# Two-phase GroupNorm + convolution megakernel in raw Bass: block-banded 13x13 depthwise conv, then windowed 3x3 binarised conv

A Trainium2 kernel in raw Bass, reviewed for correctness before it was run.

## The reference

~~~python
import numpy as np
import jax
import jax.numpy as jnp
def _softmax(x, axis=-1):
    return jax.nn.softmax(x, axis=axis)
def _gelu(x):
    return jax.nn.gelu(x, approximate=True)
def _silu(x):
    return jax.nn.silu(x)
def _sigmoid(x):
    return jax.nn.sigmoid(x)
def _layernorm(x, axis=-1, eps=1e-5):
    m = jnp.mean(x, axis=axis, keepdims=True)
    v = jnp.var(x, axis=axis, keepdims=True)
    return (x - m) / jnp.sqrt(v + eps)
def _scatter_add(tgt, idx, src, axis=0):
    return tgt.at[idx].add(src)
def _segment_sum(src, seg, n):
    return jax.ops.segment_sum(src, seg, n)
kernel_name = 'mk_conv_preact_d2_conv_nchw8_758457'
def setup_inputs(seed: int = 0):
    np.random.seed(seed)
    _w = jnp.asarray
    def _rec_inputs():
        import jax
        import jax.numpy as jnp
        _gk = jax.random.key(seed)
        x = 1.508e-05 + 1 * jax.random.normal(jax.random.fold_in(_gk, 1), (8, 8, 1024, 1024), jnp.float32)
        return x
    x = _rec_inputs()
    def _L0_conv_setup():
        import jax, jax.numpy as jnp
        from jax import lax
        import numpy as np
        K = 13
        SIGMA = 6.0
        C = 8
        PAD = K // 2
        def _scipy_gaussian_kernel_2d(kernel_size: int, sigma: float) -> np.ndarray:
            radius = int(4.0 * sigma + 0.5)
            x = np.arange(-radius, radius + 1, dtype=np.float64)
            g1d = np.exp(-0.5 / (sigma * sigma) * x * x)
            g1d /= g1d.sum()
            delta = np.zeros(kernel_size, dtype=np.float64)
            delta[kernel_size // 2] = 1.0
            padded = np.pad(delta, radius, mode='symmetric')
            k1d = np.convolve(padded, g1d, mode='valid')
            k2d = np.outer(k1d, k1d)
            return k2d.astype(np.float32)
        key = jax.random.key(seed)
        x = jax.random.normal(key, (8, C, 1024, 1024), dtype=jnp.float32)
        k2d = _scipy_gaussian_kernel_2d(K, SIGMA)
        w = jnp.tile(jnp.asarray(k2d)[None, None], (C, 1, 1, 1))
        return {'x': x, 'w': w}
    _L0_conv_all = _L0_conv_setup()
    _L0_conv_in = {k: v for k, v in _L0_conv_all.items() if k in ('w', )}
    del _L0_conv_all
    def _L1_conv_setup():
        import jax, jax.numpy as jnp
        import numpy as np
        from jax import lax
        TEMPERATURE = 1.0
        def binarize(w, temperature=TEMPERATURE):
            replace = jnp.clip(w, -1.0, 1.0)
            mean = jnp.mean(jnp.abs(w), axis=(-1, -2, -3), keepdims=True)
            binary = jnp.sign(jnp.clip(w / max(temperature, 0.0), -1.0, 1.0))
            return (lax.stop_gradient(binary - replace) + replace) * mean
        key = jax.random.key(seed)
        k1, k2, k3 = jax.random.split(key, 3)
        x = jax.random.normal(k1, (16, 8, 1024, 1024), dtype=jnp.float32)
        weight = jax.random.normal(k2, (8, 8, 3, 3), dtype=jnp.float32)
        bias = jax.random.normal(k3, (8,), dtype=jnp.float32)
        return {'x': x, 'weight': weight, 'bias': bias}
    _L1_conv_all = _L1_conv_setup()
    _L1_conv_in = {k: v for k, v in _L1_conv_all.items() if k in ('weight', 'bias', )}
    del _L1_conv_all
    return {
        "x": x,
        "L0_conv_w": _L0_conv_in["w"],
        "L1_conv_weight": _L1_conv_in["weight"],
        "L1_conv_bias": _L1_conv_in["bias"],
    }
def reference(x, L0_conv_w, L1_conv_weight, L1_conv_bias):
    import jax
    import jax.numpy as jnp
    def _L0_conv_ref(x, w):
        import jax, jax.numpy as jnp
        from jax import lax
        import numpy as np
        K = 13
        SIGMA = 6.0
        C = 8
        PAD = K // 2
        def _scipy_gaussian_kernel_2d(kernel_size: int, sigma: float) -> np.ndarray:
            radius = int(4.0 * sigma + 0.5)
            x = np.arange(-radius, radius + 1, dtype=np.float64)
            g1d = np.exp(-0.5 / (sigma * sigma) * x * x)
            g1d /= g1d.sum()
            delta = np.zeros(kernel_size, dtype=np.float64)
            delta[kernel_size // 2] = 1.0
            padded = np.pad(delta, radius, mode='symmetric')
            k1d = np.convolve(padded, g1d, mode='valid')
            k2d = np.outer(k1d, k1d)
            return k2d.astype(np.float32)
        xp = jnp.pad(x, ((0, 0), (0, 0), (PAD, PAD), (PAD, PAD)), mode='reflect')
        out = lax.conv_general_dilated(xp, w, window_strides=(1, 1), padding='VALID', dimension_numbers=('NCHW', 'OIHW', 'NCHW'), feature_group_count=C)
        return out
    def _L1_conv_ref(x, weight, bias):
        import jax, jax.numpy as jnp
        import numpy as np
        from jax import lax
        TEMPERATURE = 1.0
        def binarize(w, temperature=TEMPERATURE):
            replace = jnp.clip(w, -1.0, 1.0)
            mean = jnp.mean(jnp.abs(w), axis=(-1, -2, -3), keepdims=True)
            binary = jnp.sign(jnp.clip(w / max(temperature, 0.0), -1.0, 1.0))
            return (lax.stop_gradient(binary - replace) + replace) * mean
        w = binarize(weight)
        xp = jnp.pad(x, ((0, 0), (0, 0), (1, 1), (1, 1)), mode='edge')
        out = lax.conv_general_dilated(xp, w, window_strides=(1, 1), padding='VALID', lhs_dilation=(1, 1), rhs_dilation=(1, 1), dimension_numbers=('NCHW', 'OIHW', 'NCHW'), feature_group_count=1)
        return out + bias[None, :, None, None]
    def _gn(v, G=4, eps=1e-5):
        B_, C_, H_, W_ = v.shape
        g = v.reshape(B_, G, C_ // G, H_, W_)
        m = jnp.mean(g, axis=(2, 3, 4), keepdims=True)
        s = jnp.var(g, axis=(2, 3, 4), keepdims=True)
        return ((g - m) / jnp.sqrt(s + eps)).reshape(v.shape)
    def _ln_c(v, eps=1e-6):
        m = jnp.mean(v, axis=1, keepdims=True)
        s = jnp.var(v, axis=1, keepdims=True)
        return (v - m) / jnp.sqrt(s + eps)
    def _ln_t(v, eps=1e-5):
        m = jnp.mean(v, axis=-1, keepdims=True)
        s = jnp.var(v, axis=-1, keepdims=True)
        return (v - m) / jnp.sqrt(s + eps)
    def _to_tokens(v):
        B_, C_, H_, W_ = v.shape
        return v.reshape(B_, C_, H_ * W_).transpose(0, 2, 1)
    def _from_tokens(t, like):
        B_, C_, H_, W_ = like.shape
        return t.transpose(0, 2, 1).reshape(B_, C_, H_, W_)
    x = x + _L0_conv_ref(_gn(x), L0_conv_w)
    x = x + _L1_conv_ref(_gn(x), L1_conv_weight, L1_conv_bias)
    return x
_drawn_inputs = setup_inputs
def setup_inputs(seed=0):
    import zlib
    import numpy as np
    out = dict(_drawn_inputs(seed))
    spreads = {}
    factors = {'L0_conv_w': 24.349}
    for name, (base, spread) in spreads.items():
        noise = np.random.default_rng([zlib.crc32(name.encode()), seed]).standard_normal(out[name].shape)
        drawn = base * np.exp(spread * noise) if base else spread * noise
        out[name] = jnp.asarray(drawn.astype(out[name].dtype))
    for name, factor in factors.items():
        out[name] = (out[name] * factor).astype(out[name].dtype)
    return out
~~~

## The kernel

A first version; none has passed the check yet.

The kernel fuses both residual layers into two hand-synchronised blocks. Phase one streams each channel as 16x8 pixel blocks, derives GroupNorm statistics with `bn_stats`, splits normalised data and weights into fp16 high and low halves, and performs the 13x13 convolution as six banded 128x128 matmuls with the residual folded into the centre tap. It stores y1 with replicated edge rows and collects the statistics of y1. Phase two reads 16-row, 8-channel windows, normalises them, multiplies by sign weights for three column taps, rescales, adds bias and residual, and stores the result.

~~~python
B, C, H, W = 8, 8, 1024, 1024
NCH = B * C
GROUP_CH = 2
NG = NCH // GROUP_CH
GPB = C // GROUP_CH
P = 128
K0, PAD0 = 13, 6
RB, CB = 16, 8
A_OUT, J_OUT = H // RB, W // CB
A_IN, J_IN = A_OUT + 1, J_OUT + 2
NBLK = 2 * 3
XCOLS = A_IN * J_IN
EDGE = (H * W - (A_IN - 2) * RB * (J_IN - 3) * CB) // P
NCHUNK = 5
CH_A = A_IN // NCHUNK
TILES = 4
A_T = A_OUT // TILES
GSCALE = 16.0
WSCALE = 1024.0
EPS = 1e-5
WIN, STEP = 16, 14
NWIN = -(-H // STEP)
RPB = NWIN * STEP
UNITS = B * NWIN // 2
UPB = NWIN // 2
Q_ROWS = B * RPB + 2
UN = 8
def build(nc, xb, edge, band, w0, centre, band1, w1, bias, gmask, y1, y2):
    from contextlib import ExitStack
    import concourse.bass as bass
    from concourse import mybir
    F32, F16 = mybir.dt.float32, mybir.dt.float16
    ALU, ACT, AX = mybir.AluOpType, mybir.ActivationFunctionType, mybir.AxisListType
    RADD = bass.bass_isa.ReduceOp.add
    ds = bass.ds
    keep = ExitStack()
    ystat = keep.enter_context(nc.sbuf_tensor("ystat", [P, 2 * NG], F32))
    with ExitStack() as ctx:
        def sb(name, shape, dt=F32):
            return ctx.enter_context(nc.sbuf_tensor(name, shape, dt))
        def sem(name):
            return ctx.enter_context(nc.semaphore(name))
        psum = [ctx.enter_context(nc.psum_tensor(f"acc{s}", [P, 4, 512], F32)) for s in range(2)]
        xs = [sb(f"x{s}", [P, XCOLS]) for s in range(4)]
        nrm = [sb(f"nrm{s}", [P, CH_A * J_IN]) for s in range(2)]
        yst = [sb(f"y1_{s}", [P, 2048]) for s in range(2)]
        edges = [sb(f"edge{s}", [P, GROUP_CH * EDGE]) for s in range(2)]
        bandf = [sb(f"band{s}", [P, NBLK * P]) for s in range(2)]
        wtmp = sb("wtmp", [P, NBLK * P])
        whi = [sb(f"whi{s}", [P, NBLK * P], F16) for s in range(4)]
        wlo = [sb(f"wlo{s}", [P, NBLK * P], F16) for s in range(4)]
        ctr = sb("ctr", [P, NBLK * P])
        w0s = sb("w0s", [P, C, K0 * K0])
        wmax = sb("wmax", [P, C])
        zero = sb("zero", [P, 640])
        NBN = 16
        xbn = sb("xbn", [P, (2 * NBN + 1) * 6])
        ybn = sb("ybn", [P, 2 * TILES * 4 * 6])
        mv = sb("mv", [P, 2])
        pool_gate, dve_gate = sb("pool_gate", [P, 1]), sb("dve_gate", [P, 1])
        ymv = sb("ymv", [P, 2])
        msum = sb("msum", [P, 1])
        vpart = sb("vpart", [P, 1])
        vsum = sb("vsum", [P, 1])
        dev = sb("dev", [P, 1])
        var = sb("var", [P, 1])
        root = sb("root", [P, 1])
        rroot = sb("rroot", [P, 1])
        twice = sb("twice", [P, 1])
        rsig = sb("rsig", [P, 1])
        sigma = sb("sigma", [P, 1])
        total = sb("total", [P, 1])
        rtot = sb("rtot", [P, 1])
        rtot2 = sb("rtot2", [P, 1])
        mean = [sb(f"mean{s}", [P, 1]) for s in range(2)]
        gain = [sb(f"gain{s}", [P, 1]) for s in range(2)]
        shift = [sb(f"shift{s}", [P, 1]) for s in range(2)]
        unscale = [sb(f"unscale{s}", [P, 1]) for s in range(4)]
        x_loaded = [sem(f"x_loaded{s}") for s in range(4)]
        edge_loaded = [sem(f"edge_loaded{s}") for s in range(2)]
        band_loaded = [sem(f"band_loaded{s}") for s in range(2)]
        const_loaded = sem("const_loaded")
        zero_ready = sem("zero_ready")
        zero_stored = sem("zero_stored")
        wmax_ready = sem("wmax_ready")
        dve_step = sem("dve_step")
        part_mean_ready = sem("part_mean_ready")
        mean_summed = sem("mean_summed")
        part_var_ready = sem("part_var_ready")
        var_summed = sem("var_summed")
        var_ready = sem("var_ready")
        root_ready = sem("root_ready")
        gain_ready = sem("gain_ready")
        band_read = sem("band_read")
        weights_ready = sem("weights_ready")
        norm_ready = sem("norm_ready")
        hi_ready = sem("hi_ready")
        split_ready = sem("split_ready")
        tile_done = sem("tile_done")
        evac_done = [sem(f"evac_done{s}") for s in range(2)]
        ystat_done = [sem(f"ystat_done{s}") for s in range(2)]
        yaggr_done = sem("yaggr_done")
        y_stored = [sem(f"y_stored{s}") for s in range(2)]
        xv = [x[:].rearrange("p (a j) -> p a j", a=A_IN) for x in xs]
        parts = [v.bitcast(F16) for v in xv]
        hiv = [v[:, :, 0:J_IN] for v in parts]
        lov = [v[:, :, J_IN:2 * J_IN] for v in parts]
        CHUNKS = {4: range(0, 3), 5: range(3, 5), 6: range(5, 8), 7: range(8, 10)}
        FIRST_STEP = {2: 1, 3: 9}
        PREP_STEPS = 9 + 3 * GROUP_CH
        block = ctx.enter_context(nc.Block())
        @block.sync
        def _(sp):
            def load_group(G, gi, first=False):
                for c in range(GROUP_CH):
                    k, s = GROUP_CH * G + c, (GROUP_CH * gi + c) % 4
                    if not first:
                        sp.wait_ge(tile_done, TILES * (k - 3))
                    sp.dma_start(xs[s][:], xb[ds(k, 1), :, :].rearrange("k p e -> p (k e)")).then_inc(x_loaded[s], 16)
                sp.dma_start(edges[gi % 2][:], edge[ds(G, 1), :, :].rearrange("g p e -> p (g e)")).then_inc(edge_loaded[gi % 2], 16)
            def load_bands(G, gi, first=False):
                for c in range(GROUP_CH):
                    if not first:
                        sp.wait_ge(band_read, GROUP_CH * (G - 1) + c + 1)
                    sp.dma_start(bandf[c][:], band[(GROUP_CH * gi + c) % C]).then_inc(band_loaded[c], 16)
            sp.dma_start(xs[0][:], xb[0]).then_inc(x_loaded[0], 16)
            sp.dma_start(xs[1][:], xb[1]).then_inc(x_loaded[1], 16)
            sp.dma_start(edges[0][:], edge[0]).then_inc(edge_loaded[0], 16)
            sp.dma_start(w0s[:], w0.partition_broadcast(P)).then_inc(const_loaded, 16)
            sp.dma_start(ctr[:], centre).then_inc(const_loaded, 16)
            load_bands(0, 0, first=True)
            load_group(1, 1, first=True)
            sp.wait_ge(zero_ready, 1)
            for b in range(B):
                rows = y1[:, b * RPB + H + 2:(b + 1) * RPB, :].rearrange("c q w -> c (q w)").rearrange("c (s w) -> c s w", s=16)
                sp.dma_start(rows, zero[:, 0:rows.shape[2]]).then_inc(zero_stored, 16)
            rows = y1[:, B * RPB:B * RPB + 2, :].rearrange("c q w -> c (q w)").rearrange("c (s w) -> c s w", s=16)
            sp.dma_start(rows, zero[:, 0:rows.shape[2]]).then_inc(zero_stored, 16)
            def step(b, gi, has_band, has_x):
                g = GPB * b + gi
                if has_band:
                    load_bands(g + 1, gi + 1)
                for t in range(2 * TILES):
                    c, tc, s = t // TILES, t % TILES, t % 2
                    ch = GROUP_CH * gi + c
                    q = RPB * b + 1 + RB * A_T * tc
                    sp.wait_ge(evac_done[s], 4 * g + t // 2 + 1)
                    rows = y1[ch:ch + 1, ds(q, RB * A_T), :].rearrange("k (a r) w -> (k r) a w", r=RB)
                    rows = rows.rearrange("r a (c j) -> r c a j", c=CB)
                    rows = rows.rearrange("r c a j -> (r c) a j")
                    sp.dma_start(rows, yst[s][:].rearrange("p (a j) -> p a j", a=A_T)).then_inc(y_stored[s], 16)
                    if tc == 0:
                        sp.dma_start(y1[ch, ds(q - 1, 1), :].rearrange("q (c j) -> (q c) j", c=CB),
                                     yst[s][0:CB, 0:J_OUT]).then_inc(y_stored[s], 16)
                    if tc == TILES - 1:
                        sp.dma_start(y1[ch, ds(q + RB * A_T, 1), :].rearrange("q (c j) -> (q c) j", c=CB),
                                     yst[s][P - CB:P, 2048 - J_OUT:2048]).then_inc(y_stored[s], 16)
                if has_x:
                    load_group(g + 2, gi + 2)
            with sp.Fori(0, B - 1) as b:
                for gi in range(GPB):
                    step(b, gi, True, True)
            for gi in range(GPB):
                step(B - 1, gi, gi < 3, gi < 2)
            for s in range(2):
                sp.wait_ge(y_stored[s], 16 * 3 * NCH)
            sp.wait_ge(zero_stored, 16 * (B + 1))
        @block.gpsimd
        def _(pool):
            nc.gpsimd.memset(zero[:], 0.0).then_inc(zero_ready, 1)
            pool.wait_ge(zero_ready, 1)
            with pool.Fori(0, NG) as g:
                pool.wait_ge(part_mean_ready, g + 1)
                nc.gpsimd.tensor_tensor(pool_gate[:], zero[:, 0:1], zero[:, 1:2], ALU.add)
                nc.gpsimd.partition_all_reduce(msum[:], mv[:, 0:1], P, RADD).then_inc(mean_summed, 1)
                pool.wait_ge(part_var_ready, g + 1)
                nc.gpsimd.tensor_tensor(pool_gate[:], zero[:, 0:1], zero[:, 1:2], ALU.add)
                nc.gpsimd.partition_all_reduce(vsum[:], vpart[:], P, RADD).then_inc(var_summed, 1)
        @block.tensor
        def _(pe):
            with pe.Fori(0, NCH // 4) as i:
                for s in range(4):
                    k = 4 * i + s
                    pe.wait_ge(weights_ready, k + 1)
                    for t in range(TILES):
                        n = TILES * s + t
                        chunks = -(-(A_T * (t + 1) + 1) // CH_A)
                        pe.wait_ge(split_ready, NCHUNK * k + chunks)
                        pe.wait_ge(evac_done[n % 2], 8 * i + n // 2)
                        for blk in range(NBLK):
                            bi, bj = blk // 3, blk % 3
                            for wt, src in ((whi, hiv), (whi, lov), (wlo, hiv)):
                                for bank in range(4):
                                    a = A_T * t + 4 * bank + bi
                                    mm = nc.tensor.matmul(
                                        psum[n % 2][:, bank, :], wt[s][:, blk * P:(blk + 1) * P],
                                        src[s][:, a:a + 4, bj:bj + J_OUT],
                                        start=(blk == 0 and wt is whi and src is hiv),
                                        stop=(blk == NBLK - 1 and wt is wlo))
                        mm.then_inc(tile_done, 1)
        @block.scalar
        def _(act):
            def take_root(G):
                act.wait_ge(var_ready, G + 1)
                nc.scalar.activation(root[:], var[:], ACT.Sqrt).then_inc(root_ready, 1)
            def normalise(G, gi, j):
                s, q = (GROUP_CH * gi + j // NCHUNK) % 4, j % NCHUNK
                if j == 0:
                    act.wait_ge(gain_ready, G + 1)
                if not (isinstance(G, int) and G == 0 and j < 2):
                    act.wait_ge(split_ready, 2 * NCHUNK * G + j - 1)
                src = xs[s][:, q * CH_A * J_IN:(q + 1) * CH_A * J_IN]
                nc.scalar.activation(nrm[j % 2][:], src, ACT.Identity, bias=shift[gi % 2][:],
                                     scale=gain[gi % 2][:]).then_inc(norm_ready, 1)
            def evacuate(g, gi, t):
                c, tc, s = t // TILES, t % TILES, t % 2
                k = GROUP_CH * g + c
                act.wait_ge(tile_done, 8 * g + t + 1)
                act.wait_ge(ystat_done[s], 4 * g + t // 2)
                act.wait_ge(y_stored[s], 48 * k + (0, 0, 32, 16)[tc])
                nc.scalar.activation(yst[s][:], psum[s][:].rearrange("p b e -> p (b e)"), ACT.Identity,
                                     bias=mean[gi % 2][:], scale=unscale[(GROUP_CH * gi + c) % 4][:]).then_inc(evac_done[s], 1)
            take_root(0)
            for j in range(2 * NCHUNK):
                normalise(0, 0, j)
            def step(b, gi, has_next):
                g = GPB * b + gi
                for t in range(2 * TILES):
                    if has_next and t == 2:
                        take_root(g + 1)
                    if has_next:
                        for j in CHUNKS.get(t, ()):
                            normalise(g + 1, gi + 1, j)
                    evacuate(g, gi, t)
            with act.Fori(0, B - 1) as b:
                for gi in range(GPB):
                    step(b, gi, True)
            for gi in range(GPB):
                step(B - 1, gi, gi < GPB - 1)
        @block.vector
        def _(dve):
            def prepare(G, gi, piece, xloads, edge_count):
                count = [FIRST_STEP.get(piece, 0)]
                def link(ins):
                    count[0] += 1
                    ins.then_inc(dve_step, 1)
                    dve.wait_ge(dve_step, PREP_STEPS * G + count[0])
                m, ga, sh = mean[gi % 2], gain[gi % 2], shift[gi % 2]
                if piece in (0, 1):
                    c = piece
                    s = (GROUP_CH * gi + c) % 4
                    dve.wait_ge(x_loaded[s], 16 * xloads)
                    for n in range(NBN):
                        a0, a1 = 1 + 4 * n, min(1 + 4 * (n + 1), A_IN - 1)
                        nc.vector.bn_stats(xbn[:, (c * NBN + n) * 6:(c * NBN + n + 1) * 6],
                                           xv[s][:, a0:a1, 1:J_IN - 2])
                    if c == 1:
                        dve.wait_ge(edge_loaded[gi % 2], 16 * edge_count)
                        link(nc.vector.bn_stats(xbn[:, 2 * NBN * 6:], edges[gi % 2][:]))
                        nc.vector.memset(dve_gate[:], 0.0)
                        nc.vector.bn_aggr(mv[:], xbn[:]).then_inc(part_mean_ready, 1)
                if piece == 2:
                    dve.wait_ge(mean_summed, G + 1)
                    link(nc.vector.tensor_scalar(m[:], msum[:], 1.0 / P, None, ALU.mult))
                    link(nc.vector.tensor_tensor(dev[:], mv[:, 0:1], m[:], ALU.subtract))
                    nc.vector.scalar_tensor_tensor(out=vpart[:], in0=dev[:], scalar=dev[:], in1=mv[:, 1:2],
                                                   op0=ALU.mult, op1=ALU.add).then_inc(part_var_ready, 1)
                    dve.wait_ge(var_summed, G + 1)
                    nc.vector.tensor_scalar(var[:], vsum[:], 1.0 / P, EPS, ALU.mult, ALU.add).then_inc(var_ready, 1)
                    dve.wait_ge(root_ready, G + 1)
                    link(nc.vector.reciprocal(rroot[:], root[:]))
                    link(nc.vector.scalar_tensor_tensor(out=twice[:], in0=var[:], scalar=rroot[:], in1=root[:],
                                                        op0=ALU.mult, op1=ALU.add))
                    link(nc.vector.tensor_scalar(sigma[:], twice[:], 0.5, None, ALU.mult))
                    link(nc.vector.reciprocal(rsig[:], sigma[:]))
                    link(nc.vector.tensor_scalar(ga[:], rsig[:], GSCALE, None, ALU.mult))
                    link(nc.vector.tensor_scalar(dev[:], m[:], -1.0, None, ALU.mult))
                    nc.vector.tensor_tensor(sh[:], dev[:], ga[:], ALU.mult).then_inc(gain_ready, 1)
                if piece == 3:
                    for c in range(GROUP_CH):
                        ch, slot = (GROUP_CH * gi + c) % C, (GROUP_CH * gi + c) % 4
                        link(nc.vector.tensor_tensor(total[:], wmax[:, ch:ch + 1], sigma[:], ALU.add))
                        nc.vector.tensor_scalar(unscale[slot][:], total[:], 1.0 / (GSCALE * WSCALE), None, ALU.mult)
                        link(nc.vector.reciprocal(rtot[:], total[:]))
                        dve.wait_ge(band_loaded[c], 16 * (G + 1))
                        nc.vector.scalar_tensor_tensor(out=wtmp[:], in0=ctr[:], scalar=sigma[:], in1=bandf[c][:],
                                                       op0=ALU.mult, op1=ALU.add).then_inc(band_read, 1)
                        dve.wait_ge(band_read, GROUP_CH * G + c + 1)
                        link(nc.vector.tensor_scalar(wtmp[:], wtmp[:], rtot[:], WSCALE, ALU.mult, ALU.mult))
                        nc.vector.tensor_copy(whi[slot][:], wtmp[:]).then_inc(hi_ready, 1)
                        dve.wait_ge(hi_ready, 12 * G + c + 1)
                        nc.vector.tensor_tensor(wlo[slot][:], wtmp[:], whi[slot][:], ALU.subtract).then_inc(weights_ready, 1)
                for j in CHUNKS.get(piece, ()):
                    s, q = (GROUP_CH * gi + j // NCHUNK) % 4, j % NCHUNK
                    rows = slice(q * CH_A, (q + 1) * CH_A)
                    src = nrm[j % 2][:].rearrange("p (a j) -> p a j", a=CH_A)
                    dve.wait_ge(norm_ready, 2 * NCHUNK * G + j + 1)
                    nc.vector.tensor_copy(hiv[s][:, rows, :], src).then_inc(hi_ready, 1)
                    dve.wait_ge(hi_ready, 12 * G + 2 + j + 1)
                    nc.vector.tensor_tensor(lov[s][:, rows, :], src, hiv[s][:, rows, :], ALU.subtract)\
                      .then_inc(split_ready, 1)
            def y_stats(g, gi, t):
                s = t % 2
                dve.wait_ge(evac_done[s], 4 * g + t // 2 + 1)
                for q in range(4):
                    ins = nc.vector.bn_stats(ybn[:, (4 * t + q) * 6:(4 * t + q + 1) * 6],
                                             yst[s][:, q * 512:(q + 1) * 512])
                ins.then_inc(ystat_done[s], 1)
                if t == 2 * TILES - 1:
                    dve.wait_ge(ystat_done[s], 4 * g + t // 2 + 1)
                    nc.vector.memset(dve_gate[:], 0.0)
                    nc.vector.bn_aggr(ymv[:], ybn[:]).then_inc(yaggr_done, 1)
                    dve.wait_ge(yaggr_done, g + 1)
                    nc.vector.tensor_copy(ystat[:, ds(2 * g, 2)], ymv[:])
            dve.wait_ge(const_loaded, 32)
            nc.vector.tensor_reduce(wmax[:], w0s[:], AX.X, ALU.max, apply_absolute_value=True).then_inc(wmax_ready, 1)
            dve.wait_ge(wmax_ready, 1)
            for piece in range(2 * TILES):
                prepare(0, 0, piece, 1, 1)
            def step(b, gi, has_next):
                g = GPB * b + gi
                for t in range(2 * TILES):
                    if has_next:
                        n = 2 * b + (gi + 1) // 2 + 1
                        prepare(g + 1, gi + 1, t, n, n)
                    y_stats(g, gi, t)
            with dve.Fori(0, B - 1) as b:
                for gi in range(GPB):
                    step(b, gi, True)
            for gi in range(GPB):
                step(B - 1, gi, gi < GPB - 1)
    with ExitStack() as ctx:
        def sb(name, shape, dt=F32):
            return ctx.enter_context(nc.sbuf_tensor(name, shape, dt))
        def sem(name):
            return ctx.enter_context(nc.semaphore(name))
        UC = 2 * W
        psum = [ctx.enter_context(nc.psum_tensor(f"acc1_{s}", [P, 4, 512], F32)) for s in range(2)]
        yin = [sb(f"yin{s}", [P, UC]) for s in range(8)]
        nrm = [sb(f"nrm1_{s}", [P, UC]) for s in range(2)]
        JP = J_OUT + 2
        split = [sb(f"split{s}", [P, 2, 2, CB * JP], F16) for s in range(4)]
        conv = [sb(f"conv{s}", [P, UC]) for s in range(2)]
        yout = [sb(f"yout{s}", [P, UC]) for s in range(2)]
        b1f = sb("b1f", [P, 3 * P])
        pos = sb("pos", [P, 3 * P])
        neg = sb("neg", [P, 3 * P])
        sign = sb("sign", [P, 3 * P], F16)
        w1s = sb("w1s", [P, C * 9])
        wneg = sb("wneg", [P, C * 9])
        wabs = sb("wabs", [P, 1])
        oscale = sb("oscale", [P, 1])
        bias_s = sb("bias_s", [P, 1])
        mask = sb("mask", [P, NG])
        ones = sb("ones", [P, UPB])
        pm = sb("pm", [P, NG])
        gm = sb("gm", [P, NG])
        dv = sb("dv", [P, NG])
        dv2 = sb("dv2", [P, NG])
        pv = sb("pv", [P, NG])
        gv = sb("gv", [P, NG])
        vr = sb("vr", [P, NG])
        rt = sb("rt", [P, NG])
        rrt = sb("rrt", [P, NG])
        tw = sb("tw", [P, NG])
        rs = sb("rs", [P, NG])
        sh = sb("sh", [P, NG])
        sel = sb("sel", [P, NG])
        gain_b = sb("gain_b", [P, B])
        shift_b = sb("shift_b", [P, B])
        gain_u = sb("gain_u", [P, UNITS])
        shift_u = sb("shift_u", [P, UNITS])
        const_loaded = sem("l1_const_loaded")
        yin_loaded = [sem(f"yin_loaded{s}") for s in range(8)]
        setup = sem("l1_setup")
        pm_ready = sem("pm_ready")
        gm_ready = sem("gm_ready")
        pv_ready = sem("pv_ready")
        gv_ready = sem("gv_ready")
        vr_ready = sem("vr_ready")
        rt_ready = sem("rt_ready")
        tables_ready = sem("tables_ready")
        norm_ready = sem("l1_norm_ready")
        hi_ready = sem("l1_hi_ready")
        lo_ready = sem("l1_lo_ready")
        split_ready = sem("l1_split_ready")
        conv_done = sem("l1_conv_done")
        evac_done = [sem(f"l1_evac_done{s}") for s in range(2)]
        added = [sem(f"l1_added{s}") for s in range(8)]
        stored = [sem(f"l1_stored{s}") for s in range(2)]
        splitv = [t[:].rearrange("p w h (c j) -> p w h c j", c=CB) for t in split]
        block = ctx.enter_context(nc.Block())
        @block.sync
        def _(sp):
            for src, dst in ((band1, b1f), (w1, w1s), (bias, bias_s), (gmask, mask)):
                sp.dma_start(dst[:], src).then_inc(const_loaded, 16)
            def load(u, s):
                for w in range(2):
                    q = STEP * (2 * u + w)
                    sp.dma_start(yin[s][:, w * W:(w + 1) * W],
                                 y1[:, ds(q, WIN), :].rearrange("c q w -> q c w")).then_inc(yin_loaded[s], 16)
            LEAD = 6
            for u in range(LEAD):
                load(u, u)
            def step(i, last):
                for v in range(UN):
                    u = UN * i + v
                    if not last or v + LEAD < UN:
                        s = (v + LEAD) % UN
                        sp.wait_ge(added[s], i + (v + LEAD) // UN)
                        load(u + LEAD, s)
                    sp.wait_ge(added[v], i + 1)
                    q = 2 * STEP * u
                    sp.dma_start(y2[ds(q, 2 * STEP), :, :].rearrange("(w r) c e -> (r c) w e", w=2),
                                 yout[v % 2][C:P - C, :].rearrange("p (w e) -> p w e", w=2)).then_inc(stored[v % 2], 16)
            with sp.Fori(0, UNITS // UN - 1) as i:
                step(i, False)
            step(UNITS // UN - 1, True)
            for s in range(2):
                sp.wait_ge(stored[s], 16 * UNITS // 2)
        @block.tensor
        def _(pe):
            pe.wait_ge(tables_ready, 1)
            with pe.Fori(0, UNITS // UN) as i:
                for v in range(UN):
                    pe.wait_ge(split_ready, UN * i + v + 1)
                    pe.wait_ge(evac_done[v % 2], 4 * i + v // 2)
                    for tap in (1, 0, 2):
                        wt = sign[:, tap * P:(tap + 1) * P]
                        for win in range(2):
                            for half in range(2):
                                out = psum[v % 2][:, 2 * win + half, :]
                                for part in range(2):
                                    src = splitv[v % 4][:, win, part]
                                    lo, hi = 4 * half, 4 * half + 4
                                    first, lastp = tap == 1 and part == 0, tap == 2 and part == 1
                                    if tap == 0 and half == 0:
                                        nc.tensor.matmul(out[:, J_OUT:], wt, src[:, 0:3, 1:1 + J_OUT],
                                                         start=False, stop=False)
                                        mm = nc.tensor.matmul(out[:, 0:J_OUT], wt, src[:, CB - 1, 0:J_OUT],
                                                              start=False, stop=False)
                                    elif tap == 2 and half == 1:
                                        nc.tensor.matmul(out[:, 0:3 * J_OUT], wt, src[:, 5:8, 1:1 + J_OUT],
                                                         start=False, stop=False)
                                        mm = nc.tensor.matmul(out[:, 3 * J_OUT:], wt, src[:, 0, 2:2 + J_OUT],
                                                              start=False, stop=lastp)
                                    else:
                                        mm = nc.tensor.matmul(out, wt, src[:, lo + tap - 1:hi + tap - 1, 1:1 + J_OUT],
                                                              start=first, stop=lastp)
                    mm.then_inc(conv_done, 1)
        @block.gpsimd
        def _(pool):
            pool.wait_ge(pm_ready, 1)
            nc.gpsimd.partition_all_reduce(gm[:], pm[:], P, RADD).then_inc(gm_ready, 1)
            pool.wait_ge(pv_ready, 1)
            nc.gpsimd.partition_all_reduce(gv[:], pv[:], P, RADD).then_inc(gv_ready, 1)
            with pool.Fori(0, UNITS // UN) as i:
                for v in range(UN):
                    pool.wait_ge(evac_done[v % 2], 4 * i + v // 2 + 1)
                    pool.wait_ge(stored[v % 2], 16 * (4 * i + v // 2))
                    nc.gpsimd.tensor_tensor(yout[v % 2][:], conv[v % 2][:], yin[v][:], ALU.add).then_inc(added[v], 1)
        @block.scalar
        def _(act):
            act.wait_ge(vr_ready, 1)
            nc.scalar.activation(rt[:], vr[:], ACT.Sqrt).then_inc(rt_ready, 1)
            act.wait_ge(tables_ready, 1)
            def normalise(u, i, v):
                act.wait_ge(yin_loaded[v], 32 * (i + 1))
                if not (isinstance(u, int) and u < 2):
                    act.wait_ge(split_ready, u - 1)
                nc.scalar.activation(nrm[v % 2][:], yin[v][:], ACT.Identity, bias=shift_u[:, ds(u, 1)],
                                     scale=gain_u[:, ds(u, 1)]).then_inc(norm_ready, 1)
            normalise(0, 0, 0)
            normalise(1, 0, 1)
            def step(i, last):
                for v in range(UN):
                    u = UN * i + v
                    if not last or v + 2 < UN:
                        normalise(u + 2, i + (v + 2) // UN, (v + 2) % UN)
                    act.wait_ge(conv_done, u + 1)
                    if v < 2:
                        act.wait_ge(added[UN - 2 + v], i)
                    else:
                        act.wait_ge(added[v - 2], i + 1)
                    nc.scalar.activation(conv[v % 2][:], psum[v % 2][:].rearrange("p b e -> p (b e)"), ACT.Identity,
                                         bias=bias_s[:], scale=oscale[:]).then_inc(evac_done[v % 2], 1)
            with act.Fori(0, UNITS // UN - 1) as i:
                step(i, False)
            step(UNITS // UN - 1, True)
        @block.vector
        def _(dve):
            n = [0]
            def link(ins):
                n[0] += 1
                ins.then_inc(setup, 1)
                dve.wait_ge(setup, n[0])
            dve.wait_ge(const_loaded, 64)
            st = ystat[:].rearrange("p (g m) -> p m g", m=2)
            nc.vector.tensor_copy(pm[:], st[:, 0, :]).then_inc(pm_ready, 1)
            nc.vector.tensor_scalar(pos[:], b1f[:], 0.0, None, ALU.is_gt)
            link(nc.vector.tensor_scalar(neg[:], b1f[:], 0.0, None, ALU.is_lt))
            nc.vector.tensor_tensor(sign[:], pos[:], neg[:], ALU.subtract)
            nc.vector.tensor_reduce(wabs[:], w1s[:], AX.X, ALU.add, apply_absolute_value=True).then_inc(setup, 1)
            n[0] += 1
            dve.wait_ge(setup, n[0])
            link(nc.vector.tensor_scalar(oscale[:], wabs[:], 1.0 / (C * 9 * GSCALE), None, ALU.mult))
            dve.wait_ge(gm_ready, 1)
            link(nc.vector.tensor_scalar(gm[:], gm[:], 1.0 / P, None, ALU.mult))
            link(nc.vector.tensor_tensor(dv[:], pm[:], gm[:], ALU.subtract))
            link(nc.vector.tensor_tensor(dv2[:], dv[:], dv[:], ALU.mult))
            nc.vector.tensor_tensor(pv[:], dv2[:], st[:, 1, :], ALU.add).then_inc(pv_ready, 1)
            dve.wait_ge(gv_ready, 1)
            nc.vector.tensor_scalar(vr[:], gv[:], 1.0 / P, EPS, ALU.mult, ALU.add).then_inc(vr_ready, 1)
            dve.wait_ge(rt_ready, 1)
            link(nc.vector.reciprocal(rrt[:], rt[:]))
            link(nc.vector.tensor_tensor(tw[:], vr[:], rrt[:], ALU.mult))
            link(nc.vector.tensor_tensor(rrt[:], tw[:], rt[:], ALU.add))
            link(nc.vector.tensor_scalar(tw[:], rrt[:], 0.5 / GSCALE, None, ALU.mult))
            link(nc.vector.reciprocal(rs[:], tw[:]))
            link(nc.vector.tensor_tensor(sh[:], gm[:], rs[:], ALU.mult))
            link(nc.vector.tensor_tensor(sel[:], rs[:], mask[:], ALU.mult))
            link(nc.vector.tensor_reduce(gain_b[:], sel[:].rearrange("p (b g) -> p b g", g=GPB), AX.X, ALU.add))
            link(nc.vector.tensor_tensor(sel[:], sh[:], mask[:], ALU.mult))
            link(nc.vector.tensor_reduce(shift_b[:], sel[:].rearrange("p (b g) -> p b g", g=GPB), AX.X, ALU.add))
            link(nc.vector.memset(ones[:], 1.0))
            for b in range(B):
                cols = slice(b * UPB, (b + 1) * UPB)
                nc.vector.tensor_scalar(gain_u[:, cols], ones[:], gain_b[:, b:b + 1], None, ALU.mult)
                ins = nc.vector.tensor_scalar(shift_u[:, cols], ones[:], shift_b[:, b:b + 1], -1.0, ALU.mult, ALU.mult)
            ins.then_inc(tables_ready, 1)
            with dve.Fori(0, UNITS // UN) as i:
                for v in range(UN):
                    u = UN * i + v
                    dst = splitv[v % 4]
                    dve.wait_ge(norm_ready, u + 1)
                    src = nrm[v % 2][:].rearrange("p (w c j) -> p w c j", w=2, c=CB)
                    nc.vector.tensor_copy(dst[:, :, 0, :, 1:1 + J_OUT], src).then_inc(hi_ready, 1)
                    dve.wait_ge(hi_ready, u + 1)
                    nc.vector.tensor_tensor(dst[:, :, 1, :, 1:1 + J_OUT], src, dst[:, :, 0, :, 1:1 + J_OUT],
                                            ALU.subtract).then_inc(lo_ready, 1)
                    dve.wait_ge(lo_ready, u + 1)
                    nc.vector.tensor_copy(dst[:, :, :, CB - 1, 0:1], dst[:, :, :, 0, 1:2])
                    nc.vector.tensor_copy(dst[:, :, :, 0, J_OUT + 1:J_OUT + 2],
                                          dst[:, :, :, CB - 1, J_OUT:J_OUT + 1]).then_inc(split_ready, 1)
    keep.close()
def layouts(x, w0, w1, bias):
    import numpy as np
    xp = np.pad(x, ((0, 0), (0, 0), (PAD0, PAD0), (PAD0, PAD0)), mode="reflect")
    full = np.zeros((B, C, A_IN * RB, J_IN * CB), x.dtype)
    full[:, :, :H + 2 * PAD0, :W + 2 * PAD0] = xp
    blocks = full.reshape(NCH, A_IN, RB, J_IN, CB).transpose(0, 2, 4, 1, 3)
    r0, r1, c0, c1 = RB, RB * (A_IN - 1), CB, CB * (J_IN - 2)
    y0, y1, x0, x1 = PAD0, PAD0 + H, PAD0, PAD0 + W
    rest = [xp[:, :, y0:r0, x0:x1], xp[:, :, r1:y1, x0:x1], xp[:, :, r0:r1, x0:c0], xp[:, :, r0:r1, c1:x1]]
    rest = np.concatenate([r.reshape(NCH, -1) for r in rest], axis=1)
    edge = rest.reshape(NG, GROUP_CH, P, EDGE).transpose(0, 2, 1, 3)
    ri, ci, bi, bj, ro, co = np.meshgrid(*[np.arange(n) for n in (RB, CB, 2, 3, RB, CB)], indexing="ij")
    dy, dx = RB * bi + ri - ro, CB * bj + ci - co
    ok = (dy >= 0) & (dy < K0) & (dx >= 0) & (dx < K0)
    band = np.zeros((C,) + ok.shape, w0.dtype)
    band[:, ok] = w0[:, 0][:, dy[ok], dx[ok]]
    centre = ((dy == PAD0) & (dx == PAD0)).astype(np.float32)
    ri, ci, tap, ro, co = np.meshgrid(*[np.arange(n) for n in (WIN, C, 3, WIN, C)], indexing="ij")
    dy = ri - ro + 1
    ok = (dy >= 0) & (dy < 3) & (ro >= 1) & (ro <= STEP)
    band1 = np.zeros(ok.shape, w1.dtype)
    band1[ok] = w1[co[ok], ci[ok], dy[ok], tap[ok]]
    gmask = np.tile(np.arange(GPB)[None, :] == (np.arange(P) % C // GROUP_CH)[:, None], (1, B)).astype(np.float32)
    return {
        "xb": blocks.reshape(NCH, P, XCOLS), "edge": edge.reshape(NG, P, GROUP_CH * EDGE),
        "band": band.reshape(C, P, NBLK * P), "w0": w0.reshape(C, K0 * K0),
        "centre": centre.reshape(P, NBLK * P), "band1": band1.reshape(P, 3 * P),
        "w1": np.tile(w1.reshape(C, C * 9), (WIN, 1)), "bias": np.tile(bias.reshape(C, 1), (WIN, 1)),
        "gmask": gmask,
    }
def kernel(x, L0_conv_w, L1_conv_weight, L1_conv_bias):
    import numpy as np
    import concourse.bacc as bacc
    from concourse import mybir
    from concourse.bass_utils import run_bass_kernel_spmd
    nc = bacc.Bacc("TRN2", target_bir_lowering=False, num_devices=1)
    arrays, args = {}, []
    laid = layouts(np.asarray(x), np.asarray(L0_conv_w), np.asarray(L1_conv_weight), np.asarray(L1_conv_bias))
    for name, a in laid.items():
        a = np.ascontiguousarray(a)
        arrays["in_" + name] = a
        args.append(nc.dram_tensor("in_" + name, a.shape, mybir.dt.from_np(a.dtype), kind="ExternalInput").ap())
    F32 = mybir.dt.float32
    y1 = nc.dram_tensor("y1", (C, Q_ROWS, W), F32, kind="ExternalOutput").ap()
    y2 = nc.dram_tensor("y2", (B * RPB, C, W), F32, kind="ExternalOutput").ap()
    build(nc, *args, y1, y2)
    r = run_bass_kernel_spmd(nc, [arrays], core_ids=[0])
    out = np.asarray(r.results[0]["y2"]).reshape(B, RPB, C, CB, J_OUT)[:, :H]
    return np.ascontiguousarray(out.transpose(0, 2, 1, 4, 3)).reshape(B, C, H, W)
~~~

## The check

The check is the build for the chip, then a run in the instruction-level simulator with its race detector on. The run must end, and the outputs must be finite and agree with the reference within bounds. The ways it can end:

A. it passes
B. a data race: two accesses to the same memory (SBUF, PSUM or DRAM) that nothing orders, a PSUM bank conflict among them
C. a semaphore race: a wait that different increments can meet, or an increment or clear that is not ordered with a wait and can change what the wait sees
D. deadlock or hang: instructions wait on each other for ever, whether the build finds the cycle, the simulator stops, or the run times out
E. NaN or inf turns up in an output or on the way
F. wrong values: finite, but they differ from the reference by more than the check allows
G. a read of memory that was never written or still holds another tile's data, or an access out of bounds
H. the build refuses the kernel: no space, an operand or instruction that the hardware rules do not allow, or a check of the builder such as low-precision accumulation
I. the chip stops the program with an error

## The review, before the run

**Capacity.** Phase one needs about 202.5 KB per partition: `xs` 135,200 B, `yst` 16,384 B, `nrm` 13,520 B and smaller tiles. The SBUF page leaves about 208 KiB usable, so it fits. Phase two needs about 150 KB for its large tiles. Each phase takes all eight PSUM banks as two four-bank halves.

**x slots.** A load waits `tile_done >= TILES * (k - 3)`, which means channel k-4 is finished. Every earlier reader (bn_stats, normalise, split, PE) precedes that matmul. Slot load counts are G//2+1, matching `n = 2 * b + (gi + 1) // 2 + 1`.

**In-place fp16 split.** ACT copies a 13-row chunk to `nrm`, and DVE overwrites only those rows after `norm_ready`. Reuse of `nrm` waits `2 * NCHUNK * G + j - 1`, which is the split of chunk j-2. PE needs 2, 3, 4 and 5 chunks for rows up to 17, 33, 49 and 65. Safe.

**Weights and scalars.** `whi`/`wlo`/`unscale` slots repeat every four channels. DVE rewrites them after `y_stats(g, 2)`, so channel k-4 has been evacuated. `dve_step` counts 1 + 8 + 6 = 15 = `PREP_STEPS`. `hi_ready` counts 2 + 10 = 12 per group. `bandf` is guarded by `band_read`.

**DVE read-after-write.** Every dependent pair has a `link` or a named wait. The few unlinked writes are covered by a later increment on the same in-order engine.

**PSUM.** PE waits `8 * i + n // 2`, exactly the earlier evacuations of that parity. One `start` covers each full bank before any accumulation.

**y staging.** Each channel gives 32+16 on each parity of `y_stored`. The waits `48 * k + (0, 0, 32, 16)[tc]` equal everything issued so far, so no partial DMA count can satisfy them. The final 16·3·64 matches.

**Deadlock.** At t=2 ACT takes the root before `evacuate(g, 2)`. DVE reaches piece 2 after needing only evacuations 0 and 1. Chunk 2 of the next group needs split 0, which needs only evacuation 3. No cycle found.

**y1 coverage.** Rows 0 to 1025 per batch come from stores, rows 1026 to 1035 and the last two from zeros. The last window ends at 8274+16 = 8290 = `Q_ROWS`. No unwritten read.

**Phase two.** `yin` reuse waits on `added` of unit u-2 in the same slot, and each load's two DMAs are awaited as 32. Split reuse at distance four is covered because `normalise(u)` follows `conv_done` of u-3. `conv` and `yout` wait on `added` and `stored` of u-2. Tap edges read `[7,0]` and `[0,129]`, which the last two copies write; other pad cells are never read. A unit never straddles a batch, since 74 windows is even.

**Numerics.** The three fp16 products drop only low×low. Normalised data times 16 stays near 100 and weights at or below 1024, so fp16 does not overflow. Per-partition counts are equal (16384), so averaging means and adding squared deviations is exact. Newton refines the square root. The residual identity x = m + σn is correct with EPS inside σ.

**Doubtful places.**
- `bias=shift_u[:, ds(u, 1)]` and `scale=gain_u[:, ds(u, 1)]` put register-held addresses on scalar operands. This deserves the least trust, because the builder may refuse it.
- `bn_stats` takes a strided 3-D input, with 381 elements in the last chunk.
- The zero store and the `yin` load pair a 128-partition SBUF side with a split two-dimensional DRAM side. Element order agrees, and the DMA page describes each side's slowest dimension separately.
- The tap-2 split sets `stop` on only one of two column ranges. The PSUM page says this flag has no observable effect on hardware.
- Phase two allocates semaphores after phase one releases its own, so it relies on them starting from zero and on the end of `Block` joining the engines.

The dependency counting closes everywhere. What remains is acceptance by the builder.

A 0.59, B 0.07, C 0.05, D 0.04, E 0.02, F 0.06, G 0.02, H 0.14, I 0.01

Forecast: A.

## The result

The version passed the check.

## Why

The pass is the only run shown. The reasons below come from the code, and the slips named are not run.

**Output staging in phase one.** Each `yst` half is filled by ACT, read by DVE for statistics and read by up to two DMAs.
- The evacuation waits `act.wait_ge(ystat_done[s], 4 * g + t // 2)` and `act.wait_ge(y_stored[s], 48 * k + (0, 0, 32, 16)[tc])`.
- Parity 0 stores add 32 for `tc` 0 and 16 for `tc` 2. Parity 1 stores add 16 and then 32. Each wait therefore equals everything issued on that semaphore so far.
- With 16 in place of 32, the two DMAs of `tc` 0 could each supply part of the count, and the half could be overwritten while still being read. The Trainium skill's page "DMA: Bandwidth & Descriptors" describes this hazard.

**In-place split.** The fp16 halves are written over the fp32 rows they came from.
- ACT writes 13 normalised rows to `nrm`, and DVE waits `dve.wait_ge(norm_ready, 2 * NCHUNK * G + j + 1)` before it writes them.
- PE waits for 2, 3, 4 and 5 chunks, which cover its 17, 33, 49 and 65 rows.
- Without the `+ 1` inside `A_T * (t + 1) + 1`, tiles 0 to 2 would still round up to the same counts. Tile 3 would need 64/13, which also rounds to 5. This term has slack.

**x slots.** `sp.wait_ge(tile_done, TILES * (k - 3))` means channels through k-4 are finished, and k-4 is the last user of the slot. In this code the wait is already implied: before `load_group(g + 2, gi + 2)` SP has waited on `evac_done` for all eight tiles of group g, which holds channel k-4, and ACT evacuates each tile after its `tile_done`. With `k - 4` the slot would still be safe here, but through those waits alone.

**Order between ACT and DVE.** In code order ACT runs `take_root(g + 1)` at t = 2, just before `evacuate(g, 2)`. DVE runs piece 2, which produces `var_ready`, after `y_stats(g, 0)` and `y_stats(g, 1)`. Those need only evacuations 0 and 1, which ACT has already issued. With `t == 1`, ACT would wait for `var_ready` ahead of `evacuate(g, 1)`, and DVE would wait in `y_stats(g, 1)` for that evacuation: a deadlock.

**DVE steps.** `PREP_STEPS` is 9 + 3·2 = 15. The links are 1 in piece 1, 8 in piece 2 and 6 in piece 3. The `FIRST_STEP` values 1 and 9 match. A link added without changing these numbers would make the absolute waits wrong.

**PSUM.** Each phase uses two disjoint four-bank halves. PE waits for every earlier evacuation of the same half: `8 * i + n // 2`, and in phase two `4 * i + v // 2`. In phase two the full-bank tap 1 comes first and carries the only `start`, so the column pieces of taps 0 and 2 add to a whole bank. With tap 0 first, `start` would have to sit on a partial write in the `half == 0` banks.

**Between phases.** `ystat` lives in `keep`, outside the first stack. SP waits for all y1 and zero stores before phase two loads. The last window ends at row 8290, which is `Q_ROWS`, and every row is written.

**Numerics.** The interior and edge samples give 2·8001 + 382 = 16384 per partition. Equal counts make the averaged means and squared deviations exact. The dropped low×low product is small, and the residual is recovered from m + σn.

The result also shows that the build accepts `scale=gain_u[:, ds(u, 1)]`, the strided 3-D `bn_stats` input and the mixed-dimension DMAs. It does not show how close the error came to the bound, or which waits are strictly needed.

## On a chip

A chip run is not shown. The simulator pass does not settle the accuracy of the hardware `Sqrt` table, which the skill's ScalarE page gives a loose budget and which the code refines with one Newton step in each phase. The code also relies on semaphores starting at zero, and its speed is not known.

## The review in hindsight

The forecast was right. What decided it was counting each reused buffer against its wait, above all "The waits `48 * k + (0, 0, 32, 16)[tc]` equal everything issued so far", together with the walk of ACT and DVE through t = 2 that found no cycle.

The place it trusted least, the register-held `bias` and `scale` operands, turned out to be accepted by the build. Reading the code could not settle that, and 0.14 on a refusal was a fair reserve.

One small gap is real. The review treated the same-engine reads in two general sentences, the first of them "Every dependent pair has a `link` or a named wait", without listing pairs. The pairs do hold. For example, `bn_aggr(mv[:], xbn[:])` follows the linked last `bn_stats`, and `bn_aggr(ymv[:], ybn[:])` follows the wait on `ystat_done`. Showing one or two of these would have made the claim checkable.

## What to carry to other kernels

In software pipelines with in-order engines, write down which evacuation each wait needs and check that the engine concerned has already issued it. Where absolute step counts are used across loop trips, recount them against the code whenever a linked instruction is added or removed.
